# A change to a kernel

A Trainium2 kernel in raw Bass for eight cores. Each change is traced through the code before it is run; then its result is given, and at the end why.

## The inputs

From the reference program:

~~~python
kernel_name = 'mk_prb_d1_jaxref_1024_ab427d'
def setup_inputs(seed: int = 0):
    np.random.seed(seed)
    _w = jnp.asarray
    def _L0_attn_setup():
        import jax, jax.numpy as jnp
        import numpy as np
        import math
        D_MODEL = 1024
        EMB = 1024
        key = jax.random.key(seed)
        ks = jax.random.split(key, 9)
        s = 1.0 / math.sqrt(EMB)
        x = jax.random.normal(ks[0], (4, 2048, EMB), dtype=jnp.float32)
        W1 = jax.random.uniform(ks[1], (EMB, EMB), minval=-s, maxval=s)
        b1 = jax.random.uniform(ks[2], (EMB,), minval=-s, maxval=s)
        W2 = jax.random.uniform(ks[3], (EMB, EMB), minval=-s, maxval=s)
        b2 = jax.random.uniform(ks[4], (EMB,), minval=-s, maxval=s)
        W3 = jax.random.uniform(ks[5], (EMB, EMB), minval=-s, maxval=s)
        b3 = jax.random.uniform(ks[6], (EMB,), minval=-s, maxval=s)
        W4 = jax.random.uniform(ks[7], (EMB, EMB), minval=-s, maxval=s)
        b4 = jax.random.uniform(ks[8], (EMB,), minval=-s, maxval=s)
        return {'x': x, 'W1': W1, 'b1': b1, 'W2': W2, 'b2': b2, 'W3': W3, 'b3': b3, 'W4': W4, 'b4': b4}
    _L0_attn_in = _L0_attn_setup()
    def _L0_ffn_setup():
        import jax, jax.numpy as jnp
        import numpy as np
        OUT_FEATURES = 512
        IN_FEATURES = 512
        def _unfold_tt(G1, G2):
            W = jnp.einsum('abcd,cefg->abefdg', G1, G2)
            return W.reshape(OUT_FEATURES, IN_FEATURES)
        key = jax.random.key(seed)
        ks = jax.random.split(key, 5)
        std = np.sqrt(2.0 / IN_FEATURES).astype(np.float32)
        x = jax.random.normal(ks[0], (8, 4096, 2 * IN_FEATURES), dtype=jnp.float32)
        G1_R = jax.random.uniform(ks[1], (1, 32, 4, 32), jnp.float32, -std, std)
        G2_R = jax.random.uniform(ks[2], (4, 16, 1, 16), jnp.float32, -std, std)
        G1_I = jax.random.uniform(ks[3], (1, 32, 4, 32), jnp.float32, -std, std)
        G2_I = jax.random.uniform(ks[4], (4, 16, 1, 16), jnp.float32, -std, std)
        bias_real = jnp.zeros((OUT_FEATURES,), jnp.float32)
        bias_imag = jnp.zeros((OUT_FEATURES,), jnp.float32)
        return {'x': x, 'G1_R': G1_R, 'G2_R': G2_R, 'G1_I': G1_I, 'G2_I': G2_I, 'bias_real': bias_real, 'bias_imag': bias_imag}
    _L0_ffn_in = _L0_ffn_setup()
    _d = {
        "L0_attn_x": _L0_attn_in["x"],
        "L0_attn_W1": _L0_attn_in["W1"],
        "L0_attn_b1": _L0_attn_in["b1"],
        "L0_attn_W2": _L0_attn_in["W2"],
        "L0_attn_b2": _L0_attn_in["b2"],
        "L0_attn_W3": _L0_attn_in["W3"],
        "L0_attn_b3": _L0_attn_in["b3"],
        "L0_attn_W4": _L0_attn_in["W4"],
        "L0_attn_b4": _L0_attn_in["b4"],
        "L0_ffn_G1_R": _L0_ffn_in["G1_R"],
        "L0_ffn_G2_R": _L0_ffn_in["G2_R"],
        "L0_ffn_G1_I": _L0_ffn_in["G1_I"],
        "L0_ffn_G2_I": _L0_ffn_in["G2_I"],
        "L0_ffn_bias_real": _L0_ffn_in["bias_real"],
        "L0_ffn_bias_imag": _L0_ffn_in["bias_imag"],
    }
    _x0 = _d["L0_attn_x"]
    _d["L0_attn_x"] = jax.random.normal(jax.random.fold_in(jax.random.key(seed), 1), (8, 4096, 1024), dtype=_x0.dtype)
    del _x0
    return _d
~~~

## The kernel

This version passes the check below. Parts that the changes do not touch are left out, as marked.

~~~python
import numpy as np
import concourse.bass as bass
import concourse.mybir as mybir
from concourse.bass_utils import run_bass_kernel_spmd
from contextlib import ExitStack
F32 = mybir.dt.float32
BF16 = mybir.dt.bfloat16
AF = mybir.ActivationFunctionType
ALU = mybir.AluOpType
AX = mybir.AxisListType
D = 1024
NCORES = 8
SCALE = 0.03125
T = 4096
# ... lines 15 to 21 stand in the diff
    x_d = nc.dram_tensor("x", [T, D], F32, kind="ExternalInput").ap()
    w1_d = nc.dram_tensor("W1", [D, D], F32, kind="ExternalInput").ap()
    b1_d = nc.dram_tensor("b1", [D], F32, kind="ExternalInput").ap()
    w2_d = nc.dram_tensor("W2", [D, D], F32, kind="ExternalInput").ap()
    b2_d = nc.dram_tensor("b2", [D], F32, kind="ExternalInput").ap()
    w3_d = nc.dram_tensor("W3", [D, D], F32, kind="ExternalInput").ap()
    b3_d = nc.dram_tensor("b3", [D], F32, kind="ExternalInput").ap()
    w4_d = nc.dram_tensor("W4", [D, D], F32, kind="ExternalInput").ap()
    b4_d = nc.dram_tensor("b4", [D], F32, kind="ExternalInput").ap()
    g1r_d = nc.dram_tensor("G1R", [1, 32, 4, 32], F32, kind="ExternalInput").ap()
    g2r_d = nc.dram_tensor("G2R", [4, 16, 1, 16], F32, kind="ExternalInput").ap()
    g1i_d = nc.dram_tensor("G1I", [1, 32, 4, 32], F32, kind="ExternalInput").ap()
    g2i_d = nc.dram_tensor("G2I", [4, 16, 1, 16], F32, kind="ExternalInput").ap()
# ... lines 35 to 41 stand in the diff
    V = E(nc.sbuf_tensor("V", [128, NT, D], BF16))
    A = E(nc.sbuf_tensor("A", [128, 8, D], BF16))
    Wf = E(nc.sbuf_tensor("Wf", [128, 4, 1536], BF16))
    S = E(nc.sbuf_tensor("S", [128, 2048], F32))
    Et = E(nc.sbuf_tensor("Et", [128, 4096], BF16))
    ET = E(nc.sbuf_tensor("ET", [128, 2, 32, 128], BF16))
    GT = E(nc.sbuf_tensor("GT", [128, 8, 512], BF16))
    xr = E(nc.sbuf_tensor("xr", [128, 2, D], F32))
    cb = E(nc.sbuf_tensor("cb", [128, D], F32))
# ... lines 51 to 57 stand in the diff
    rstd = E(nc.sbuf_tensor("rstd", [128, NT], F32))
    nmr = E(nc.sbuf_tensor("nmr", [128, NT], F32))
    c2 = E(nc.sbuf_tensor("c2", [128, NT], F32))
    mx8 = E(nc.sbuf_tensor("mx8", [128, 8], F32))
    mxv = E(nc.sbuf_tensor("mxv", [128, 1], F32))
    mxr = E(nc.sbuf_tensor("mxr", [128, 1], F32))
    rraw = E(nc.sbuf_tensor("rraw", [128, 1], F32))
    rrow = E(nc.sbuf_tensor("rrow", [128, 1], F32))
    ngm = E(nc.sbuf_tensor("ngm", [128, 1], F32))
    r8 = E(nc.sbuf_tensor("r8", [128, 2, 2], F32))
# ... lines 68 to 79 stand in the diff
    bn2 = XS[:, 1, 96:112].bitcast(F32).rearrange("p (s n) -> p s n", s=4)
    vep = XS[:, 1, 112:120].bitcast(F32).unsqueeze(2)
    sd1 = XS[:, 1, 120:128].bitcast(F32).unsqueeze(2)
# ... lines 83 to 94 stand in the diff
    ring = E(nc.psum_tensor("ring", [128, 2048], F32))
    po = E(nc.psum_tensor("po", [128, 1024], F32))
    pf = E(nc.psum_tensor("pf", [128, 1024], F32))
# ... lines 98 to 127 stand in the diff
    def sq_xn(k):
        return 8 + k if k < AFOLD + 2 else 24 + k
    def sq_w2(m):
        return AFOLD + 10 + m
    def sq_w1(m):
# ... lines 133 to 173 stand in the diff
        e.dma_start(xr[:, 1, :], x_d[rows(1), :]).then_inc(d_xr[1], 16)
        for i in range(NT):
            if i == 0:
                e.wait_ge(s_vmm, NT)
            elif i >= 2:
                e.wait_ge(s_pv, i - 1)
            for h in (1, 0):
                e.wait_ge(s_exp, 2 * i + 2 - h)
                e.dma_start_transpose(
                    ET[:, i % 2, 16 * h:16 * h + 16, :],
                    Et[:, 2048 * h:2048 * (h + 1)]).then_inc(d_t[h], 16)
            if i >= 1:
                o = i - 1
                e.wait_ge(s_cmb, o + 1)
                e.dma_start(out_d[rows(o), :], xr[:, o % 2, :]).then_inc(d_out[o % 2], 16)
                if i + 1 < NT:
                    e.wait_ge(d_out[o % 2], 16 * (o // 2 + 1))
                    e.dma_start(xr[:, o % 2, :], x_d[rows(i + 1), :]
                                ).then_inc(d_xr[o % 2], 16)
        o = NT - 1
        for h in range(2):
            e.wait_ge(s_cmb, NT + h)
            e.dma_start(out_d[rows(o), h * 512:(h + 1) * 512],
                        xr[:, o % 2, h * 512:(h + 1) * 512]).then_inc(d_out[o % 2], 16)
        e.wait_ge(d_out[0], 16 * (NT // 2))
        e.wait_ge(d_out[1], 16 * (NT // 2 + 1))
    def gpsimd_program(e):
        e.memset(ident[:, :], 0.0).then_inc(s_id, 1)
        e.wait_ge(s_id, 1)
# ... lines 203 to 231 stand in the diff
        e.tensor_tensor(Wf[:, :, 512:1024], Wf[:, :, 512:1024], Wf[:, :, 0:512],
                        ALU.subtract).then_inc(s_wsum, 1)
        e.wait_ge(s_cbe, 2)
        for i in range(NT):
            if i == 0:
                e.wait_ge(s_pt[0], sq_xn(NT - 2) // 2 + 1)
                e.wait_ge(s_pt[1], sq_xn(NT - 1) // 2 + 1)
            else:
                e.wait_ge(s_k1, i)
            e.tensor_tensor(XS[:, :, :], XT[:, 0:4, rows(i)], XT[:, 4:8, rows(i)],
                            ALU.add).then_inc(s_xs, 1)
            e.wait_ge(s_rraw, i + 1)
            e.tensor_tensor(xr[:, i % 2, :], xr[:, i % 2, :], cb[:, :],
                            ALU.add).then_inc(s_cba, 1)
    def vector_program(e):
        def stats(k):
            s = k % 4
            e.wait_ge(d_xg[k % 3], 16 * (k // 3 + 1))
            e.bn_stats(bn6[:, s, 0:6], xg[k % 3][:, 0:512]).then_inc(s_bns, 1)
            e.bn_stats(bn6[:, s, 6:12], xg[k % 3][:, 512:1024]).then_inc(s_bns, 1)
            e.wait_ge(s_bns, 2 * k + 2)
            e.bn_aggr(bn2[:, s, :], bn6[:, s, :]).then_inc(s_bna, 1)
            e.wait_ge(s_bna, k + 1)
            e.tensor_scalar_add(vep[:, s, :], bn2[:, s, 1:2], 1e-5).then_inc(s_vep, 1)
        def shift(k):
            e.wait_ge(s_rstd, k + 1)
            e.tensor_scalar(nmr[:, k:k + 1], bn2[:, k % 4, 0:1], rstd[:, k:k + 1], -1.0,
                            ALU.mult, ALU.mult).then_inc(s_nmr, 1)
        def evict_xn(k):
            e.wait_ge(s_xtp, k + 1)
            e.tensor_copy(XT[:, :, rows(k)], pt[0]).then_inc(s_pt[0], 1)
        def step(k):
            if k + 3 < NT:
                shift(k + 3)
            if k + 2 < NT and k % 2 == 0:
# ... lines 267 to 303 stand in the diff
            e.wait_ge(s_w2tp, m + 1)
            e.tensor_copy(W2T[:, :, rows(m)], pt[0]).then_inc(s_pt[0], 1)
        e.wait_ge(s_w1tp, 1)
        e.tensor_copy(wring[0], pt[0]).then_inc(s_pt[0], 1)
        e.wait_ge(s_cm, 1)
        e.tensor_copy(cc[:, :], bank[3][:, 0:9]).then_inc(s_c, 1)
        for m in (2, 4, 6):
            e.wait_ge(s_w1tp, m + 1)
            e.wait_ge(s_am, m - 1)
            e.tensor_copy(wring[0], pt[0]).then_inc(s_pt[0], 1)
        e.wait_ge(s_ubm, 8)
        e.tensor_copy(ub[:, :], ring[:, 1024:2048]).then_inc(s_ub, 1)
        e.wait_ge(s_ub, 1)
# ... lines 317 to 322 stand in the diff
                        ALU.mult, ALU.add).then_inc(s_c2, 1)
        def add_k12(i):
            s = i % 2
            e.wait_ge(s_cba, i + 1)
            e.wait_ge(s_k2, i + 1)
            e.tensor_add(xr[:, s, 512:1024], xr[:, s, 512:1024], pf[:, 512:1024]
                         ).then_inc(s_add2, 1)
            e.wait_ge(s_k1, i + 1)
            e.wait_ge(s_add2, i + 1)
            both = xr[:, s, :].rearrange("p (h n) -> p h n", h=2)
            e.tensor_add(both, both, pf[:, 0:512].unsqueeze(1).broadcast_to([128, 2, 512])
                         ).then_inc(s_add1, 1)
        def sub_k3(i):
            s = i % 2
            e.wait_ge(s_k3, i + 1)
            e.wait_ge(s_add1, i + 1)
            e.tensor_sub(xr[:, s, 0:512], xr[:, s, 0:512], pf[:, 512:1024]
                         ).then_inc(s_add3, 1)
        def combine(o):
            e.wait_ge(s_exp, 2 * o + 2)
            e.reduce_sum(rsm[:, :], r8[:, o % 2, :], axis=AX.X).then_inc(s_rs, 1)
            e.wait_ge(s_rs, o + 1)
            e.reciprocal(rrv[:, :], rsm[:, :]).then_inc(s_rr, 1)
            e.wait_ge(s_rr, o + 1)
            e.wait_ge(s_add3, o + 1)
        e.wait_ge(s_nsc, 1)
        e.wait_ge(s_c2, 1)
        for i in range(NT):
            for tb in range(NTB):
                e.wait_ge(s_smm, NTB * i + tb + 1)
                e.reduce_max(mx8[:, tb:tb + 1], bank[tb % 4], axis=AX.X).then_inc(s_smx, 1)
                if tb == (6 if i == 1 else 2) and i >= 1:
                    sub_k3(i - 1)
                if tb == 6:
                    e.wait_ge(d_xr[i % 2], 16 * (i // 2 + 1))
                    e.scalar_tensor_tensor(junk[:, :], xr[:, i % 2, :], 1.0, ub[:, :],
                                           ALU.mult, ALU.mult,
                                           accum_out=rraw[:, :]).then_inc(s_rraw, 1)
                    e.wait_ge(s_rraw, i + 1)
                    e.tensor_scalar(rrow[:, :], rraw[:, :], rstd[:, i:i + 1],
                                    c2[:, i:i + 1], ALU.mult, ALU.add).then_inc(s_rrow, 1)
            e.wait_ge(s_smx, NTB * (i + 1))
            e.reduce_max(mxv[:, :], mx8[:, :], axis=AX.X).then_inc(s_mxc, 1)
            e.wait_ge(s_mxc, i + 1)
            e.wait_ge(s_rrow, i + 1)
            e.tensor_add(mxr[:, :], mxv[:, :], rrow[:, :]).then_inc(s_mxr, 1)
            e.wait_ge(s_mxr, i + 1)
            if i >= 1:
                e.wait_ge(s_exp, 2 * i)
            e.scalar_tensor_tensor(ngm[:, :], mxr[:, :], rrow[:, 0:1], nsc[:, :],
                                   ALU.subtract, ALU.mult).then_inc(s_ngm, 1)
            add_k12(i)
            if i >= 1:
                o = i - 1
                combine(o)
                e.wait_ge(s_pv, o + 1)
                e.scalar_tensor_tensor(xr[:, o % 2, :], po[:, :], rrv[:, 0:1],
                                       xr[:, o % 2, :], ALU.mult, ALU.add).then_inc(s_cmb, 1)
        o = NT - 1
        sub_k3(o)
        combine(o)
        for h in range(2):
            hs = slice(h * 512, (h + 1) * 512)
            e.wait_ge(s_pvl, h + 1)
            e.scalar_tensor_tensor(xr[:, o % 2, hs], po[:, hs], rrv[:, 0:1],
                                   xr[:, o % 2, hs], ALU.mult, ALU.add).then_inc(s_cmb, 1)
    def scalar_program(e):
        def ln_rstd(k):
            e.wait_ge(s_vep, k + 1)
            e.activation(sd1[:, k % 4, :], vep[:, k % 4, :], AF.Ln).then_inc(s_ln, 1)
            e.wait_ge(s_ln, k + 1)
            e.activation(rstd[:, k:k + 1], sd1[:, k % 4, :], AF.Exp,
                         scale=-0.5).then_inc(s_rstd, 1)
        def evict_xn(k):
            e.wait_ge(s_xtp, k + 1)
            e.activation(XT[:, :, rows(k)], pt[1], AF.Identity).then_inc(s_pt[1], 1)
        def evict_v(k):
            e.wait_ge(s_vmm, k + 1)
            e.activation(V[:, k, :], big[(k + 1) % 2][:, :], AF.Identity).then_inc(s_vev, 1)
        def step(k):
            if k >= 1 and k != AFOLD:
                evict_v(k - 1)
            if k + 2 < NT and k % 2 == 1:
                evict_xn(k + 2)
            if k + 4 < NT:
                ln_rstd(k + 4)
        def evict_g(g):
            for c in range(8):
# ... lines 411 to 437 stand in the diff
            step(k)
        evict_v(AFOLD - 1)
        for m in (1, 3, 5, 7):
            e.wait_ge(s_w2tp, m + 1)
            e.activation(W2T[:, :, rows(m)], pt[1], AF.Identity).then_inc(s_pt[1], 1)
        for m in (1, 3, 5, 7):
            e.wait_ge(s_w1tp, m + 1)
            if m >= 2:
                e.wait_ge(s_am, m - 1)
            e.activation(wring[1], pt[1], AF.Identity).then_inc(s_pt[1], 1)
            for n in (m - 1, m):
                e.wait_ge(s_am, n + 1)
                e.activation(A[:, n, :], big[(n + 1) % 2][:, :], AF.Identity).then_inc(s_ae, 1)
        for k in range(AFOLD, NT - 1):
            step(k)
            if k == NT - 2:
                evict_g(0)
        evict_v(NT - 2)
        evict_v(NT - 1)
        for i in range(NT):
            for tb in range(4):
                e.wait_ge(s_smx, NTB * i + tb + 1)
                if i >= 1 and tb == 0:
                    e.wait_ge(s_exp, 2 * i)
                e.activation(S[:, tb * 512:(tb + 1) * 512], bank[tb],
                             AF.Identity).then_inc(s_scp, 1)
            e.wait_ge(s_ngm, i + 1)
            if i >= 1:
                e.wait_ge(d_t[1], 16 * i)
            e.activation(Et[:, 2048:4096], ring[:, :], AF.Exp, bias=ngm[:, 0:1],
                         scale=SCALE, accum_out=r8[:, i % 2, 1:2]).then_inc(s_exp, 1)
            if i >= 1:
                e.wait_ge(d_t[0], 16 * i)
            e.wait_ge(s_scp, 4 * i + 4)
            e.activation(Et[:, 0:2048], S[:, :], AF.Exp, bias=ngm[:, 0:1],
                         scale=SCALE, accum_out=r8[:, i % 2, 0:1]).then_inc(s_exp, 1)
            if i % 4 == 3 and i + 1 < NT:
                evict_g(i // 4 + 1)
    def tensor_program(e):
        def group(q, src, done, m):
            if q >= 2:
                e.wait_ge(s_pt[q % 2], q // 2)
            for j in range(8):
                tp = e.transpose(pt[q % 2][:, j, :], src(j), ident[:, :])
            tp.then_inc(done, 1)
        def w3_tps(m):
            e.wait_ge(d_w3[m // 2], 16)
            group(m, lambda j: W3raw[:, m, rows(j)], s_w3tp, m)
        def xn_tps(k):
            e.wait_ge(s_lnap, k + 1)
            group(sq_xn(k), lambda j: xnn[k % 2][:, rows(j)], s_xtp, k)
        def w2_tps(m):
            group(sq_w2(m), lambda j: W2raw[:, m, rows(j)], s_w2tp, m)
        def w1_tps(m):
            group(sq_w1(m), lambda j: W1raw[:, m, rows(j)], s_w1tp, m)
        def v_tile(k):
# ... lines 494 to 502 stand in the diff
                e.wait_ge(s_vev, k - 1)
            for h in range(2):
                for j in range(8):
                    mm = e.matmul(big[(k + 1) % 2][:, h * 512:(h + 1) * 512],
                                  XT[:, j, rows(k)], W34[:, j, h * 512:(h + 1) * 512],
                                  start=(j == 0), stop=(j == 7))
            mm.then_inc(s_vmm, 1)
        def g_group(g):
            for c in range(8):
                if c >= 4:
                    e.wait_ge(s_gev, 8 * g + c - 3)
                elif g >= 1:
                    e.wait_ge(s_exp, 2 * (4 * g - 1) + 1)
                elif c == 0:
                    e.wait_ge(s_ae, 8)
                    e.wait_ge(s_pt[0], sq_xn(NT - 2) // 2 + 1)
                    e.wait_ge(s_pt[1], sq_xn(NT - 1) // 2 + 1)
                    e.wait_ge(s_ub, 1)
                for k in range(8):
                    mm = e.matmul(bank[c % 4], A[:, k, rows(c)],
# ... lines 523 to 577 stand in the diff
            q = sq_w1(m)
            e.wait_ge(s_pt[q % 2], q // 2 + 1)
            if m == 4:
                e.wait_ge(s_c, 1)
            for j in range(8):
                mm = e.matmul(ring[:, 1024 + m * 128:1024 + (m + 1) * 128],
                              b2rep[:, j, :], wring[m % 2][:, j, :],
                              start=(j == 0), stop=(j == 7))
            mm.then_inc(s_ubm, 1)
            if m < 2:
                e.wait_ge(s_vev, AFOLD - 1 + m)
            else:
                e.wait_ge(s_ae, m - 1)
            for h in range(2):
                for j in range(8):
                    mm = e.matmul(big[(m + 1) % 2][:, h * 512:(h + 1) * 512],
                                  wring[m % 2][:, j, :], W2T[:, j, h * 512:(h + 1) * 512],
                                  start=(j == 0), stop=(j == 7))
            mm.then_inc(s_am, 1)
            if m + 2 < 8:
                w1_tps(m + 2)
        for k in range(AFOLD, NT):
            if k + 2 < NT:
                xn_tps(k + 2)
            if k == NT - 2:
                g_group(0)
            v_tile(k)
        def scores(i, blocks):
            for tb in blocks:
                if tb == 0 and i % 4 == 0:
                    e.wait_ge(s_gev, 8 * (i // 4) + 8)
                if tb >= 4:
                    e.wait_ge(s_scp, 4 * i + tb - 3)
                elif tb == 0 and i % 4 != 0:
                    e.wait_ge(s_exp, 2 * (i - 1) + 1)
                for c in range(8):
                    mm = e.matmul(bank[tb % 4], GT[:, c, rows(i % 4)],
                                  XT[:, c, tb * 512:(tb + 1) * 512],
                                  start=(c == 0), stop=(c == 7))
                mm.then_inc(s_smm, 1)
        def ffn12(i):
            if i == 0:
                e.wait_ge(s_wsum, 2)
                e.wait_ge(s_vev, NT - 1)
            else:
                e.wait_ge(s_add3, i)
            for c in range(4):
                mm = e.matmul(pf[:, 512:1024], XT[:, c, rows(i)], Wf[:, c, 512:1024],
                              start=(c == 0), stop=(c == 3))
            mm.then_inc(s_k2, 1)
            e.wait_ge(s_xs, i + 1)
            if i >= 1:
                e.wait_ge(s_add1, i)
            for c in range(4):
                mm = e.matmul(pf[:, 0:512], XS[:, c, :], Wf[:, c, 0:512],
                              start=(c == 0), stop=(c == 3))
            mm.then_inc(s_k1, 1)
        def ffn3(i):
            e.wait_ge(s_add2, i + 1)
            for c in range(4):
                mm = e.matmul(pf[:, 512:1024], XT[:, 4 + c, rows(i)], Wf[:, c, 1024:1536],
                              start=(c == 0), stop=(c == 3))
            mm.then_inc(s_k3, 1)
        def values(i, h):
            if h == 1:
                if i == 0:
                    e.wait_ge(s_vev, NT)
                else:
                    e.wait_ge(s_cmb, i)
            e.wait_ge(d_t[h], 16 * (i + 1))
            for tj in range(16 * h, 16 * h + 16):
                for v in range(2):
                    mm = e.matmul(po[:, v * 512:(v + 1) * 512], ET[:, i % 2, tj, :],
                                  V[:, tj, v * 512:(v + 1) * 512],
                                  start=(tj == 16), stop=(tj == 15))
            if h == 0:
                mm.then_inc(s_pv, 1)
        for i in range(NT):
            scores(i, range(4))
            if i == 1:
# ... lines 658 to 670 left out
        for h in range(2):
            for tj in range(32):
                mm = e.matmul(po[:, h * 512:(h + 1) * 512], ET[:, 1, tj, :],
                              V[:, tj, h * 512:(h + 1) * 512],
                              start=(tj == 0), stop=(tj == 31))
            mm.then_inc(s_pvl, 1)
# ... lines 677 to 706 left out
~~~

## The check

Each version is built for the chip and then run in the instruction-level simulator with its race detector on. The run must end, and the outputs must be finite and agree with the reference within bounds. A version can fail by a data race, a semaphore race, a deadlock, NaN or inf, wrong values, a read of memory that it has not written, or a refusal by the build. The simulator fills memory that was never written with NaN and refuses most reads of bytes that still belong to an earlier tile. The race detector takes semaphore waits and drains, with what follows from them, as order. Queue order serves between TensorE's matmuls and transposes, except in the row-tile case below; on another engine it does not order a compute instruction's write after an earlier compute instruction's read, whatever the distance. It also counts as data races, when nothing orders them, two engines on one PSUM bank and 32-partition quadrant, reads included; two matmuls from different row tiles of one tiling mode into one bank and quadrant; and two Pool instructions in which different Q7 cores both read or both write the same 16 partitions, the cores being counted from each operand's start partition. A wait on an engine's compute instruction covers its earlier compute instructions. Most reads of SBUF or PSUM bytes last written under another tensor's name are refused, padding included.

## Change 1, to the kernel above

~~~diff
--- before.py
+++ after.py
@@ -15,7 +15,7 @@
 NT = T // 128
 NTB = T // 512
 NGRP = NT // 4
-AFOLD = 8
+AFOLD = 16
 def build_nc():
     nc = bass.Bass("TRN2", target_bir_lowering=False,
                    dynamic_dma_scratch_size=8192)
@@ -35,7 +35,6 @@
     br_d = nc.dram_tensor("brl", [512], F32, kind="ExternalInput").ap()
     bi_d = nc.dram_tensor("bim", [512], F32, kind="ExternalInput").ap()
     out_d = nc.dram_tensor("out", [T, D], F32, kind="ExternalOutput").ap()
-    scr_d = [nc.dram_tensor(f"scr{ri}", [1024, 256], BF16).ap() for ri in range(2)]
     es = ExitStack()
     E = es.enter_context
     XT = E(nc.sbuf_tensor("XT", [128, 8, T], BF16))
@@ -51,7 +50,7 @@
     ub = E(nc.sbuf_tensor("ub", [128, D], F32))
     XS = E(nc.sbuf_tensor("XS", [128, 4, 128], BF16))
     junk = E(nc.sbuf_tensor("junk", [128, D], BF16))
-    bc = E(nc.sbuf_tensor("bc", [128, 3, 8], BF16))
+    b1c = E(nc.sbuf_tensor("b1c", [128, 8], BF16))
     cc = E(nc.sbuf_tensor("cc", [128, 9], F32))
     su = E(nc.sbuf_tensor("su", [128, 1], F32))
     nsc = E(nc.sbuf_tensor("nsc", [128, 1], F32))
@@ -68,12 +67,15 @@
     rsm = E(nc.sbuf_tensor("rsm", [128, 1], F32))
     rrv = E(nc.sbuf_tensor("rrv", [128, 1], F32))
     xg = [S[:, 0:1024], S[:, 1024:2048], xr[:, 0, :]]
-    bias_in = xr[:, 1, :]
+    b4_in = xr[:, 1, :]
+    bias_in = GT[:, 0:4, :].rearrange("p a n -> p (a n)").bitcast(F32)
     W3raw = V[:, 8:16, :]
     W4raw = V[:, 16:24, :]
     W2raw = V[:, 24:32, :]
     W2T = V[:, 16:24, :]
     W1raw = A
+    W3T = XT[:, :, 3072:4096]
+    W4half = [W4raw[:, :, 0:512], W4raw[:, :, 512:1024]]
     W34 = ET[:, :, :, :].rearrange("p a b c -> p (a b c)").rearrange("p (k n) -> p k n", k=8)
     ident = XS[:, 0, :]
     bn6 = XS[:, 1, 0:96].bitcast(F32).rearrange("p (s n) -> p s n", s=4)
@@ -83,12 +85,22 @@
     xnn = [Et[:, 0:1024], Et[:, 1024:2048]]
     wring = [Et[:, 2048:3072].rearrange("p (j n) -> p j n", j=8),
              Et[:, 3072:4096].rearrange("p (j n) -> p j n", j=8)]
-    kst = [GT[:, 4 * ri:4 * ri + 4, :].rearrange("p a n -> p (a n)")
-           .rearrange("p (q n) -> p q n", q=8) for ri in range(2)]
-    gflat = Wf[:, :, :].rearrange("p a n -> p (a n)")
-    g1p = gflat[0:4, 0:4096].bitcast(F32).rearrange("p (ri n) -> p ri n", ri=2)
-    g2n = gflat[0:4, 4096:5120].bitcast(F32).rearrange("p (ri n) -> p ri n", ri=2)
-    g2p = gflat[0:4, 5120:6144].bitcast(F32).rearrange("p (ri n) -> p ri n", ri=2)
+    aflat = A[:, :, :].rearrange("p a n -> p (a n)").bitcast(F32)
+    g1e = [aflat[:, 512 * ri:512 * (ri + 1)].rearrange("p (q d g) -> p q d g", q=4, d=8)
+           for ri in range(2)]
+    g2e = [aflat[0:64, 1024 + 128 * ri:1152 + 128 * ri].rearrange("p (d g) -> p d g", d=8)
+           for ri in range(2)]
+    g1x = [aflat[:, 1280 + 512 * ri:1792 + 512 * ri].rearrange("p (q b c) -> p q b c", q=4, b=32)
+           for ri in range(2)]
+    g2x = [aflat[:, 2304 + 64 * ri:2368 + 64 * ri].rearrange("p (c e) -> p c e", c=4)
+           for ri in range(2)]
+    identF = aflat[:, 2432:2560]
+    g1n = [aflat[:, 2560 + 32 * ri:2592 + 32 * ri] for ri in range(2)]
+    g2n = [aflat[0:64, 2624 + 16 * ri:2640 + 16 * ri] for ri in range(2)]
+    bn8 = aflat[0:24, 2656:2784]
+    wacc, wtmp = [[XT[:, 2 * u + v, 1024:3072].bitcast(F32)
+                   .rearrange("p (q b e) -> p q b e", q=2, b=32) for u in range(2)]
+                  for v in range(2)]
     rep = ub[:, :].bitcast(BF16).rearrange("p (s j n) -> p s j n", s=2, j=8)
     b2rep = rep[:, 0]
     b3rep = rep[:, 1]
@@ -98,30 +110,38 @@
     bank = [ring[:, 512 * b:512 * (b + 1)] for b in range(4)]
     pt = [bank[b].bitcast(BF16).rearrange("p (j n) -> p j n", j=8) for b in range(2)]
     big = [po, pf]
+    obank = [po[:, 0:512], po[:, 512:1024], pf[:, 0:512], pf[:, 512:1024]]
+    fold = ([(8, 0)] + [(m, 0) for m in range(4)] + [(8, 1)] + [(m, 1) for m in range(4)]
+            + [(m, h) for m in range(4, 8) for h in range(2)])
+    gps = [bank[2], bank[3]]
+    g2ps = [pf[:, 512:576], pf[:, 576:640]]
+    bps = pf[:, 640:664]
     def sem(name):
         return E(nc.semaphore(name))
-    s_kron, s_w3tp, s_w34m, s_cbm = sem("kron"), sem("w3tp"), sem("w34m"), sem("cbm")
+    s_gtp, s_w3tp, s_w34m = sem("gtp"), sem("w3tp"), sem("w34m")
     s_xtp, s_vmm, s_w2tp, s_w1tp = sem("xtp"), sem("vmm"), sem("w2tp"), sem("w1tp")
     s_cm, s_am, s_ubm = sem("cm"), sem("am"), sem("ubm")
     s_gmm, s_smm, s_pv, s_pvl = sem("gmm"), sem("smm"), sem("pv"), sem("pvl")
     s_k1, s_k2, s_k3 = sem("k1"), sem("k2"), sem("k3")
     s_pt = [sem("pt0"), sem("pt1")]
-    s_g2p, s_kev, s_rep, s_cbe = sem("g2p"), sem("kev"), sem("rep"), sem("cbe")
+    s_idf, s_g1e, s_rep, s_cbe = sem("idf"), sem("g1e"), sem("rep"), sem("cbe")
+    s_wdv = sem("wdv")
     s_bns, s_bna, s_vep, s_nmr = sem("bns"), sem("bna"), sem("vep"), sem("nmr")
     s_c, s_ub, s_su, s_c2 = sem("c"), sem("ub"), sem("su"), sem("c2")
     s_smx, s_mxc, s_rraw, s_rrow = sem("smx"), sem("mxc"), sem("rraw"), sem("rrow")
     s_mxr, s_ngm, s_rs = sem("mxr"), sem("ngm"), sem("rs")
     s_add1, s_add2, s_add3 = sem("add1"), sem("add2"), sem("add3")
     s_rr, s_cmb = sem("rr"), sem("cmb")
-    s_kea, s_ln, s_rstd, s_w34e = sem("kea"), sem("ln"), sem("rstd"), sem("w34e")
+    s_g2e, s_g1x, s_g2x = sem("g2e"), sem("g1x"), sem("g2x")
+    s_ln, s_rstd, s_w34e = sem("ln"), sem("rstd"), sem("w34e")
     s_vev, s_ae, s_gev, s_scp, s_exp = sem("vev"), sem("ae"), sem("gev"), sem("scp"), sem("exp")
     s_id, s_nsc, s_lnap, s_wsum, s_cba = sem("id"), sem("nsc"), sem("lnap"), sem("wsum"), sem("cba")
-    s_xs = sem("xs")
+    s_xs, s_wpl = sem("xs"), sem("wpl")
     d_g, d_bb, d_bc = sem("d_g"), sem("d_bb"), sem("d_bc")
-    d_w4, d_w2, d_w1 = sem("d_w4"), sem("d_w2"), sem("d_w1")
+    d_w2, d_w1 = sem("d_w2"), sem("d_w1")
+    d_w4 = [sem("d_w4a"), sem("d_w4b")]
     d_w3 = [sem(f"d_w3{k}") for k in range(4)]
     d_xg = [sem(f"d_xg{k}") for k in range(3)]
-    d_scw, d_wf = sem("d_scw"), sem("d_wf")
     d_xr = [sem("d_xr0"), sem("d_xr1")]
     d_t = [sem("d_t0"), sem("d_t1")]
     d_out = [sem("d_out0"), sem("d_out1")]
@@ -133,41 +153,45 @@
         return AFOLD + 18 + m
     def rows(k):
         return slice(k * 128, (k + 1) * 128)
+    def weight_products(e, u, ri, qp, done, n):
+        ws = [128, 2, 32, 16]
+        qs = slice(2 * qp, 2 * qp + 2)
+        dst = (Wf[:, qs, 512 * ri:512 * (ri + 1)]
+               .rearrange("p q (b e) -> p q b e", b=32))
+        def product(out, c):
+            e.tensor_tensor(out, g1x[ri][:, qs, :, c].unsqueeze(3).broadcast_to(ws),
+                            g2x[ri][:, c, :].unsqueeze(1).unsqueeze(1).broadcast_to(ws),
+                            ALU.mult).then_inc(done, 1)
+        if n:
+            e.wait_ge(done, n)
+        product(wacc[u], 0)
+        for c in range(1, 4):
+            product(wtmp[u], c)
+            e.wait_ge(done, n + 2 * c)
+            e.tensor_tensor(wacc[u] if c < 3 else dst, wacc[u], wtmp[u], ALU.add
+                            ).then_inc(done, 1)
+            if c < 3:
+                e.wait_ge(done, n + 2 * c + 1)
     def sync_program(e):
-        e.dma_start(g1p[:, 0, :], bass.AP(
-            g1r_d.tensor, 0, [[32, 4], [128, 32], [1, 32]])).then_inc(d_g, 16)
-        e.dma_start(g1p[:, 1, :], bass.AP(
-            g1i_d.tensor, 0, [[32, 4], [128, 32], [1, 32]])).then_inc(d_g, 16)
-        e.dma_start(g2n[:, 0, :], bass.AP(
-            g2r_d.tensor, 0, [[256, 4], [1, 256]])).then_inc(d_g, 16)
-        e.dma_start(g2n[:, 1, :], bass.AP(
-            g2i_d.tensor, 0, [[256, 4], [1, 256]])).then_inc(d_g, 16)
+        for ri, (g1, g2) in enumerate(((g1r_d, g2r_d), (g1i_d, g2i_d))):
+            e.dma_start(g1n[ri], bass.AP(g1.tensor, 0, [[32, 128], [1, 32]])).then_inc(d_g, 16)
+            e.dma_start(g2n[ri], bass.AP(g2.tensor, 0, [[16, 64], [1, 16]])).then_inc(d_g, 16)
+        for s, b_d in enumerate((b1_d, b2_d, b3_d)):
+            e.dma_start(bn8[8 * s:8 * s + 8, :], bass.AP(b_d.tensor, 0, [[128, 8], [1, 128]])
+                        ).then_inc(d_bc, 16)
+        e.wait_ge(d_w3[2], 16)
         for k in range(3):
             e.dma_start(xg[k], x_d[rows(k), :]).then_inc(d_xg[k], 16)
-        e.dma_start(cb[:, :], bass.AP(b4_d.tensor, 0, [[0, 128], [1, 1024]])
-                    ).then_inc(d_bb, 16)
-        e.dma_start(bias_in[:, 0:512], bass.AP(br_d.tensor, 0, [[0, 128], [1, 512]])
-                    ).then_inc(d_bb, 16)
-        e.dma_start(bias_in[:, 512:1024], bass.AP(bi_d.tensor, 0, [[0, 128], [1, 512]])
-                    ).then_inc(d_bb, 16)
-        for ri in range(2):
-            e.wait_ge(s_kev, 4 * ri + 4)
-            e.wait_ge(s_kea, 4 * ri + 4)
-            e.dma_start(scr_d[ri].rearrange("(q p) n -> p q n", p=128),
-                        kst[ri]).then_inc(d_scw, 16)
         for k in range(3, NT):
             e.wait_ge(s_lnap, k - 2)
             e.dma_start(xg[k % 3], x_d[rows(k), :]).then_inc(d_xg[k % 3], 16)
-            if k >= 12 and k % 2 == 0 and k < 28:
-                ri, q = divmod((k - 12) // 2, 4)
-                if k == 12:
-                    e.wait_ge(d_scw, 32)
-                    e.wait_ge(s_kron, 16)
-                e.dma_start(
-                    Wf[:, q, ri * 512:(ri + 1) * 512]
-                    .rearrange("p (b e) -> p b e", b=32),
-                    bass.AP(scr_d[ri].tensor, q * 2048, [[16, 128], [8192, 32], [1, 16]])
-                ).then_inc(d_wf, 16)
+            if k == 24:
+                e.dma_start(b4_in, bass.AP(b4_d.tensor, 0, [[0, 128], [1, 1024]])
+                            ).then_inc(d_bb, 16)
+                e.dma_start(bias_in[:, 0:512], bass.AP(br_d.tensor, 0, [[0, 128], [1, 512]])
+                            ).then_inc(d_bb, 16)
+                e.dma_start(bias_in[:, 512:1024], bass.AP(bi_d.tensor, 0, [[0, 128], [1, 512]])
+                            ).then_inc(d_bb, 16)
         e.wait_ge(s_lnap, NT)
         e.dma_start(xr[:, 0, :], x_d[rows(0), :]).then_inc(d_xr[0], 16)
         e.wait_ge(s_cbe, 2)
@@ -203,29 +227,42 @@
         e.affine_select(out=ident[:, :], in_=ident[:, :],
                         compare_op=ALU.not_equal, fill=1.0, base=0,
                         pattern=[[-1, 128]], channel_multiplier=1).then_inc(s_id, 1)
-        e.dma_start(W4raw, w4_d.rearrange("(c p) n -> p c n", p=128)).then_inc(d_w4, 16)
-        for k in range(4):
-            e.dma_start(W3raw[:, 2 * k:2 * k + 2, :],
-                        w3_d[256 * k:256 * (k + 1), :]
-                        .rearrange("(c p) n -> p c n", p=128)).then_inc(d_w3[k], 16)
-        for s, b_d in enumerate((b1_d, b2_d, b3_d)):
-            e.dma_start(bc[:, s, :], bass.AP(b_d.tensor, 0, [[1, 128], [128, 8]]),
-                        allow_slow_non_contiguous=True).then_inc(d_bc, 16)
+        def load_w4(h):
+            e.dma_start(W4half[h], w4_d[:, 512 * h:512 * (h + 1)]
+                        .rearrange("(c p) n -> p c n", p=128)).then_inc(d_w4[h], 16)
+        def load_pair(dst, src, k, done):
+            e.dma_start(dst[:, 2 * k:2 * k + 2, :],
+                        src[256 * k:256 * (k + 1), :]
+                        .rearrange("(c p) n -> p c n", p=128)).then_inc(done, 16)
+        load_w4(0)
+        load_pair(W3raw, w3_d, 0, d_w3[0])
+        load_pair(W3raw, w3_d, 1, d_w3[1])
+        load_w4(1)
+        load_pair(W3raw, w3_d, 2, d_w3[2])
+        load_pair(W3raw, w3_d, 3, d_w3[3])
+        load_pair(W2raw, w2_d, 0, d_w2)
+        load_pair(W2raw, w2_d, 1, d_w2)
         e.memset(nsc[:, :], -SCALE).then_inc(s_nsc, 1)
+        e.wait_ge(s_g2x, 2)
+        e.wait_ge(s_g1x, 2)
+        weight_products(e, 1, 1, 1, s_wpl, 0)
         def ln_apply(k):
             e.wait_ge(s_nmr, k + 1)
             if k >= 2:
                 e.wait_ge(s_xtp, k - 1)
             e.tensor_scalar(xnn[k % 2], xg[k % 3], rstd[:, k:k + 1], nmr[:, k:k + 1],
                             ALU.mult, ALU.add).then_inc(s_lnap, 1)
-        ln_apply(0)
-        ln_apply(1)
-        e.dma_start(W2raw, w2_d.rearrange("(c p) n -> p c n", p=128)).then_inc(d_w2, 16)
-        e.dma_start(W1raw[:, :, :],
-                    w1_d.rearrange("(c p) n -> p c n", p=128)).then_inc(d_w1, 16)
-        for k in range(2, NT):
+        for k in range(NT):
             ln_apply(k)
-        e.wait_ge(d_wf, 128)
+            if k in (1, 3):
+                load_pair(W2raw, w2_d, 2 + k // 2, d_w2)
+            elif k in (5, 7, 9, 11):
+                if k == 5:
+                    e.wait_ge(s_wdv, 21)
+                    e.wait_ge(s_wpl, 7)
+                load_pair(W1raw, w1_d, (k - 5) // 2, d_w1)
+        e.wait_ge(s_wdv, 21)
+        e.wait_ge(s_wpl, 7)
         e.tensor_tensor(Wf[:, :, 1024:1536], Wf[:, :, 0:512], Wf[:, :, 512:1024],
                         ALU.add).then_inc(s_wsum, 1)
         e.wait_ge(s_wsum, 1)
@@ -267,37 +304,40 @@
                 evict_xn(k + 2)
             if k + 4 < NT:
                 stats(k + 4)
+        def evict_w3(m):
+            e.wait_ge(s_w3tp, m + 1)
+            e.tensor_copy(W3T[:, :, rows(m)], pt[0]).then_inc(s_pt[0], 1)
+        e.wait_ge(s_id, 2)
+        e.tensor_copy(identF, ident[:, :]).then_inc(s_idf, 1)
         e.wait_ge(d_g, 64)
-        e.tensor_copy(g2p[:, :, :].rearrange("p ri (g e) -> p ri g e", g=16),
-                      g2n[:, :, :].rearrange("p ri (e g) -> p ri g e", e=16)
-                      ).then_inc(s_g2p, 1)
-        for n in range(8):
-            ri, q = divmod(2 * n, 8)
-            e.wait_ge(s_kron, 2 * n + 1)
-            e.tensor_copy(kst[ri][:, q, :], bank[2][:, 0:256]).then_inc(s_kev, 1)
+        for ri in range(2):
+            e.tensor_copy(g1e[ri], g1n[ri].rearrange("p (q d) -> p q d", q=4)
+                          .unsqueeze(3).broadcast_to([128, 4, 8, 16])).then_inc(s_g1e, 1)
+        e.wait_ge(s_gtp, 3)
+        for ri in range(2):
+            e.tensor_copy(g2x[ri].rearrange("p c e -> p (c e)"), g2ps[ri]).then_inc(s_g2x, 1)
+        e.tensor_copy(b1c[:, :], bps[:, 0:8]).then_inc(s_rep, 1)
+        for s in range(2):
+            e.tensor_copy(rep[:, s], bps[:, 8 * s + 8:8 * s + 16].unsqueeze(2)
+                          .broadcast_to([128, 8, 128])).then_inc(s_rep, 1)
+        e.wait_ge(s_g2x, 2)
+        e.wait_ge(s_g1x, 1)
+        weight_products(e, 0, 0, 0, s_wdv, 0)
+        evict_w3(0)
+        evict_w3(2)
+        weight_products(e, 0, 0, 1, s_wdv, 7)
+        evict_w3(4)
+        evict_w3(6)
         stats(0)
         stats(1)
+        shift(0)
         stats(2)
-        shift(0)
         shift(1)
-        for m in (0, 2, 4, 6):
-            e.wait_ge(s_w3tp, m + 1)
-            if m >= 2:
-                e.wait_ge(s_w34m, m - 1)
-            e.tensor_copy(wring[0], pt[0]).then_inc(s_pt[0], 1)
-        e.wait_ge(d_bc, 48)
-        e.tensor_copy(b2rep, bc[:, 1, :].unsqueeze(2).broadcast_to([128, 8, 128])
-                      ).then_inc(s_rep, 1)
-        e.tensor_copy(b3rep, bc[:, 2, :].unsqueeze(2).broadcast_to([128, 8, 128])
-                      ).then_inc(s_rep, 1)
+        evict_xn(0)
+        shift(2)
         stats(3)
-        shift(2)
-        evict_xn(0)
-        e.wait_ge(d_bb, 48)
-        e.wait_ge(s_cbm, 1)
-        e.tensor_add(cb[:, :], cb[:, :], po[:, :]).then_inc(s_cbe, 1)
-        e.wait_ge(s_cbe, 1)
-        e.tensor_add(cb[:, :], cb[:, :], bias_in).then_inc(s_cbe, 1)
+        e.wait_ge(s_g1x, 2)
+        weight_products(e, 0, 1, 0, s_wdv, 14)
         for k in range(AFOLD):
             step(k)
         for m in (0, 2, 4, 6):
@@ -317,6 +357,11 @@
         e.reduce_sum(su[:, :], ub[:, :], axis=AX.X).then_inc(s_su, 1)
         for k in range(AFOLD, NT):
             step(k)
+        e.wait_ge(d_bb, 48)
+        e.wait_ge(s_w34e, 6)
+        e.tensor_add(cb[:, :], cb[:, :], b4_in).then_inc(s_cbe, 1)
+        e.wait_ge(s_cbe, 1)
+        e.tensor_add(cb[:, :], cb[:, :], bias_in).then_inc(s_cbe, 1)
         e.wait_ge(s_su, 1)
         e.wait_ge(s_nmr, NT)
         e.tensor_scalar(c2[:, :], nmr[:, :], su[:, 0:1], cc[:, 8:9],
@@ -411,27 +456,44 @@
                 e.wait_ge(s_gmm, 8 * g + c + 1)
                 if c == 0:
                     if g == 0:
-                        e.wait_ge(d_scw, 32)
+                        e.wait_ge(s_cbe, 2)
                         e.wait_ge(s_c, 1)
                     else:
                         e.wait_ge(s_smm, NTB * 4 * g)
                 e.activation(GT[:, c, :], bank[c % 4], AF.Identity,
                              bias=cc[:, c:c + 1]).then_inc(s_gev, 1)
-        for n in range(8):
-            ri, q = divmod(2 * n + 1, 8)
-            e.wait_ge(s_kron, 2 * n + 2)
-            e.activation(kst[ri][:, q, :], bank[3][:, 0:256], AF.Identity).then_inc(s_kea, 1)
+        def evict_w3(m):
+            e.wait_ge(s_w3tp, m + 1)
+            e.activation(W3T[:, :, rows(m)], pt[1], AF.Identity).then_inc(s_pt[1], 1)
+        def evict_w34(n0, n1):
+            for n in range(n0, n1):
+                m, h = fold[n]
+                hs = slice(512 * h, 512 * (h + 1))
+                e.wait_ge(s_w34m, n + 1)
+                e.activation(W34[:, m, hs] if m < 8 else cb[:, hs], obank[n % 4],
+                             AF.Identity).then_inc(s_w34e, 1)
+        e.wait_ge(d_g, 64)
+        for ri in range(2):
+            e.activation(g2e[ri], g2n[ri].unsqueeze(1).broadcast_to([64, 8, 16]),
+                         AF.Identity).then_inc(s_g2e, 1)
+        for ri in range(2):
+            e.wait_ge(s_gtp, ri + 1)
+            e.activation(g1x[ri].rearrange("p q b c -> p (q b c)"), gps[ri], AF.Identity
+                         ).then_inc(s_g1x, 1)
+        evict_w34(0, 1)
+        evict_w3(1)
+        evict_w34(1, 3)
+        evict_w3(3)
+        evict_w34(3, 8)
+        evict_w3(5)
+        evict_w34(8, 12)
+        evict_w3(7)
+        evict_w34(12, 14)
         ln_rstd(0)
+        evict_w34(14, 16)
         ln_rstd(1)
+        evict_w34(16, 18)
         ln_rstd(2)
-        for m in (1, 3, 5, 7):
-            e.wait_ge(s_w3tp, m + 1)
-            if m >= 2:
-                e.wait_ge(s_w34m, m - 1)
-            e.activation(wring[1], pt[1], AF.Identity).then_inc(s_pt[1], 1)
-            for n in (m - 1, m):
-                e.wait_ge(s_w34m, n + 1)
-                e.activation(W34[:, n, :], big[n % 2][:, :], AF.Identity).then_inc(s_w34e, 1)
         ln_rstd(3)
         evict_xn(1)
         for k in range(AFOLD):
@@ -494,9 +556,7 @@
             q = sq_xn(k)
             e.wait_ge(s_pt[q % 2], q // 2 + 1)
             if k == 0:
-                e.wait_ge(s_w34e, 8)
-            elif k == 1:
-                e.wait_ge(s_cbe, 1)
+                e.wait_ge(s_w34e, 18)
             elif k in (AFOLD, AFOLD + 1):
                 e.wait_ge(s_ae, k - AFOLD + 7)
             else:
@@ -523,55 +583,67 @@
                                   XT[:, k, g * 512:(g + 1) * 512],
                                   start=(k == 0), stop=(k == 7))
                 mm.then_inc(s_gmm, 1)
-        e.wait_ge(d_g, 64)
-        e.wait_ge(s_g2p, 1)
-        for n in range(16):
-            ri, q = divmod(n, 8)
-            if n >= 2:
-                e.wait_ge((s_kev, s_kea)[n % 2], n // 2)
-            e.matmul(bank[2 + n % 2][:, 0:256], g1p[:, ri, rows(q)], g2p[:, ri, :],
-                     start=True, stop=True).then_inc(s_kron, 1)
-        e.wait_ge(s_id, 2)
+        e.wait_ge(s_idf, 1)
+        for ri in range(2):
+            e.wait_ge(s_g1e, ri + 1)
+            for q in range(4):
+                mm = e.matmul(gps[ri][:, rows(q)],
+                              g1e[ri][:, q].rearrange("p d g -> p (d g)"), identF,
+                              start=True, stop=True)
+            mm.then_inc(s_gtp, 1)
+        e.wait_ge(s_g2e, 2)
+        for ri in range(2):
+            e.matmul(g2ps[ri], g2e[ri].rearrange("p d g -> p (d g)"), identF[0:64, 0:64],
+                     start=True, stop=True)
+        e.wait_ge(d_bc, 48)
+        e.matmul(bps, bn8, identF[0:24, 0:24], start=True, stop=True).then_inc(s_gtp, 1)
+        def fold34(n0, n1):
+            for n in range(n0, n1):
+                m, h = fold[n]
+                e.wait_ge(d_w4[h], 16)
+                if m < 8:
+                    e.wait_ge(s_pt[m % 2], m // 2 + 1)
+                else:
+                    e.wait_ge(s_rep, 3)
+                if n == 3:
+                    e.wait_ge(s_g2x, 2)
+                elif n >= 4:
+                    e.wait_ge(s_w34e, n - 3)
+                for j in range(8):
+                    mm = e.matmul(obank[n % 4],
+                                  W3T[:, j, rows(m)] if m < 8 else b3rep[:, j, :],
+                                  W4half[h][:, j, :], start=(j == 0), stop=(j == 7))
+                mm.then_inc(s_w34m, 1)
+        fold34(0, 1)
         w3_tps(0)
         w3_tps(1)
-        e.wait_ge(d_w4, 16)
-        for m in range(8):
-            e.wait_ge(s_pt[m % 2], m // 2 + 1)
-            if m >= 2:
-                e.wait_ge(s_w34e, m - 1)
-            for h in range(2):
-                for j in range(8):
-                    mm = e.matmul(big[m % 2][:, h * 512:(h + 1) * 512],
-                                  wring[m % 2][:, j, :], W4raw[:, j, h * 512:(h + 1) * 512],
-                                  start=(j == 0), stop=(j == 7))
-            mm.then_inc(s_w34m, 1)
-            if m + 2 < 8:
-                w3_tps(m + 2)
+        fold34(1, 3)
+        w3_tps(2)
+        w3_tps(3)
+        fold34(3, 8)
+        w3_tps(4)
+        w3_tps(5)
+        fold34(8, 12)
+        w3_tps(6)
+        w3_tps(7)
+        fold34(12, 18)
         xn_tps(0)
         xn_tps(1)
-        e.wait_ge(s_rep, 2)
-        e.wait_ge(s_w34e, 7)
-        for h in range(2):
-            for j in range(8):
-                mm = e.matmul(po[:, h * 512:(h + 1) * 512], b3rep[:, j, :],
-                              W4raw[:, j, h * 512:(h + 1) * 512],
-                              start=(j == 0), stop=(j == 7))
-        mm.then_inc(s_cbm, 1)
         for k in range(AFOLD):
             xn_tps(k + 2)
             v_tile(k)
-        e.wait_ge(d_w2, 16)
+        e.wait_ge(d_w2, 64)
         for m in range(8):
             w2_tps(m)
-        e.wait_ge(d_w1, 16)
+        e.wait_ge(d_w1, 64)
         w1_tps(0)
         w1_tps(1)
         for m in range(8):
             for j in range(8):
-                e.matmul(bank[3][:, m:m + 1], W2T[:, j, rows(m)], bc[:, 0, j:j + 1],
+                e.matmul(bank[3][:, m:m + 1], W2T[:, j, rows(m)], b1c[:, j:j + 1],
                          start=(j == 0), stop=(j == 7))
         for j in range(8):
-            mm = e.matmul(bank[3][:, 8:9], b2rep[:, j, :], bc[:, 0, j:j + 1],
+            mm = e.matmul(bank[3][:, 8:9], b2rep[:, j, :], b1c[:, j:j + 1],
                           start=(j == 0), stop=(j == 7))
         mm.then_inc(s_cm, 1)
         for m in range(8):
~~~

### Trace

1. Hunks in order.
 - `AFOLD` goes from 8 to 16.
 - `scr_d` is removed, and `bc` becomes `b1c`.
 - `b4_in` is `xr[:,1]`, `bias_in` moves to `GT`, `W3T` is `XT` columns 3072:4096, and `W4half` is added.
 - `kst` and `gflat` go. `g1e`…`bn8` are laid in `A`; `wacc`/`wtmp` lie in `XT` columns 1024:3072.
 - `obank`, `gps`, `g2ps` and `bps` name PSUM, `fold` lists the (m, h) pairs in order, and the semaphores are renamed.
 - `weight_products` is added. The sync and gpsimd loads are reordered and split.
 - Vector gets `evict_w3`, the expansions and a late `cb` sum. Scalar gets `g2e`, `g1x` and `evict_w34`. Tensor gets expansion matmuls and `fold34`.

2. AFOLD numbering. `sq_xn(0..17)` is 8..25, `sq_w2` is 26..33, `sq_w1` is 34..41 and `sq_xn(18)` is 42, so the sequence has no gap and parity is kept. `step(15)` covers `xn_tps(17)`; Vector evicts even tiles to 16 and Scalar odd tiles to 17. A-fold m=0 writes `big[1]` after `s_vev` 15, and tile 14 used `big[1]`. m=1 waits 16, for tile 15 in `big[0]`. v_tile 16 waits `s_ae` 7 (n=6, also `big[1]`), and v_tile 17 waits 8. These agree.

3. V aliasing. Tiles 8..15 now overwrite `W3raw` before the A fold. v_tile(0) waits `s_w34e` 18, after every W3 transpose. `W2T` (V 16:24) overwrites W4 only after `s_w2tp`, which follows `fold34` on TensorE, whose matmuls complete in order. V 24:32 keeps W2 until after the A fold.

4. Layout of `A`. In fp32 words the pieces are g1e 0:1024, g2e 1024:1280, g1x 1280:2304, g2x 2304:2432, identF 2432:2560, g1n to 2624, g2n to 2656 and bn8 to 2784, inside 4096. None overlap. Each is written before it is read: `d_g` 64 is four DMAs, `d_bc` 48 is three, and PE waits `s_idf`, `s_g1e`, `s_g2e` and `d_bc`.

5. Are the expansion values right? g1n row b*4+c, column d; g1e repeats each d over 16 g. The matmul against `identF` gives out[p, b*4+c] = G1[b,c,8q+p//16], which matches g1x "q b c". g2n row c*16+e gives g2x[p,c,e] = G2[c,e,p%16]. The product summed over c lands at column b*16+e, input row (8q+p//16)*16+p%16, which is the `abefdg` order. For biases, row 8s+j yields column 8s+j, as `bc` had it. Each matmul pairs fp32 with fp32, with K 128, 64 or 24 on both operands. All three start at partition 0, so no two of these are row tiles at different positions.

6. `weight_products` counts. From n=0: product 1; product 2, wait 2, add 3, wait 3; product 4, wait 4, add 5, wait 5; product 6, wait 6, add 7. That is seven per call, so Vector's calls start at 0, 7 and 14 and end at 21, and Pool ends at 7. Overwriting `wtmp` waits for the add that read it, and `wacc` in the next call waits `n`. The q-pairs (0,0), (0,1), (1,0) and (1,1) cover Wf once. Operands have three free dimensions: 2, 32, 16. Pool touches only SBUF.

7. Can XT scratch meet a normalized tile? `evict_xn(8)` on Vector writes 1024 onward. It needs `s_xtp` 9, which needs `s_lnap` 9, issued by Pool after its products; that orders Pool's `wacc[1]`. Vector's own final products had `s_nmr` ticks after them that feed the same chain, and `evict_xn(9)` on Scalar gets the same ordering through `s_nmr` 10. W3T is overwritten from tile 24, after `fold34` has ended in PE order.

8. W1 load over the scratch. Pool waits `s_wdv` 21 and `s_wpl` 7 at k=5. Vector's tick 21 follows its `s_gtp` 3 wait, which covers all PE reads of g1e, g2e, bn8 and identF. Could Pool's wait cycle? Vector's last product call needs only `s_g1x` 2 and stands before `step(0)`; Pool at k=3 needs `shift(3)` from step 0, later than those products. No cycle.

9. PSUM. gps uses banks 2 and 3. Scalar reads bank 2 after `s_gtp` 1 while PE writes bank 3 or pf. g2ps and bps share `obank[3]`, and Vector reads them after `s_gtp` 3. Fold n=3 names only `s_g2x`, so are the bps reads covered? Fold n=0 is (8,0) and waits `s_rep` 3, the last of those reads, before anything later on PE. For n≥4, `s_w34e` n−3 frees `obank[n%4]`. v_tile(1) lost its `s_cbe` wait, but `s_w34e` 18 at k=0 freed po, and the cb sum no longer reads PSUM.

10. Fold interleave for deadlock. PE: fold 0, tps 0,1, fold 1–2, tps 2,3, fold 3–7, tps 4,5, fold 8–11, tps 6,7, fold 12–17. Scalar: evict 0, w3(1), evict 1–2, w3(3), evict 3–7, w3(5), evict 8–11, w3(7), evict 12–13. Fold 10 (4,0) needs `s_pt[0]` 3, and Vector gives `evict_w3(4)` with no later dependence. Fold 12 (5,0) needs `s_pt[1]` 3, given before evict 8. Fold 16 (7,0) needs `s_pt[1]` 4, given by w3(7). `ln_rstd(0)` needs `stats(0)`, reached after `evict_w3(6)`. `shift(0)` comes before `stats(2)`, and Scalar's `ln_rstd(2)` waits for that. `evict_xn(0)` needs lnap 1, which needs only nmr 1 and Pool's products. `stats(3)` needs the xg reload after lnap 1. All advance.

11. Slot reuse on Vector. `stats(4)` overwrites bn slot 0, read by `shift(0)`. Queue order does not serve there. The `d_xg[1]` 32 wait follows lnap 2, hence nmr 2, which covers it.

12. Late biases. At k=24 three DMAs give `d_bb` 48. `xr[:,1]` has no earlier user; its x reload waits `s_cbe` 2. GT is written by `evict_g(0)` only after `s_cbe` 2. Scalar blocks there at k=30, but Vector's last needs are `ln_rstd(31)` from Scalar's step 27 and xtp 31 from PE's k=28, so the sum is reached. cb halves are fold 0 and 5, hence `s_w34e` 6.

13. DMA semaphores. W2 and W1 each use four loads, and PE waits the full 64, so partial increments cannot mislead. W2 pairs are 0, 1, 2, 3 and W1 pairs 0..3. Each W4 half has its own semaphore, in line with the DMA page of the Trainium skill, which asks for the full count before data is trusted. The two `rep` copies go to `ub`; its final write follows `s_ubm` 8, after all readers.

14. Weighing. No fault was found in values, ordering or counts. The riskiest new access is fold n=3 overwriting bps in `obank[3]`, closed by `e.wait_ge(s_rep, 3)` at n=0; next is scratch in XT, closed by the lnap chain. What remains is a builder objection to the small fp32 matmuls of K=64 and K=24, for which nothing printed gives cause. The forecast is a pass.

Verdict before the run: it passes the check (chance of passing: 87 in 100).

### Result

The version passed the check.

## Why change 1 passed

A near version failed with a data race:

~~~text
PsumBankConflict: PSUM bank conflict (core 0): DVE READ(pf) and the earlier Activation READ(pf) both use PSUM bank 7, partitions 0-31, and nothing orders them: the earlier instruction is Activation instruction #5 and engine DVE is only synchronized with Activation instructions through #2.
Prior Instruction I-9593 : ACT Activation out=[dt.float32@A_set+2304:[[4096, 128], [1, 64]]] in=[dt.float32@pf_set+512:[[1024, 128], [1, 64]], 0, 1, 0] func=ActivationFunctionType.Identity  update:S[gx]++1
Current Instruction I-683 : DVE TensorCopy out=[dt.bfloat16@b1c_set:[[8, 128], [1, 8]]] in=[dt.float32@pf_set+640:[[1024, 128], [1, 8]]]  update:S[rep]++1
~~~

From that version to this one:

~~~diff
--- before.py
+++ after.py
@@ -133,5 +133,5 @@
     s_add1, s_add2, s_add3 = sem("add1"), sem("add2"), sem("add3")
     s_rr, s_cmb = sem("rr"), sem("cmb")
-    s_g2e, s_gx = sem("g2e"), sem("gx")
+    s_g2e, s_g1x, s_g2x = sem("g2e"), sem("g1x"), sem("g2x")
     s_ln, s_rstd, s_w34e = sem("ln"), sem("rstd"), sem("w34e")
     s_vev, s_ae, s_gev, s_scp, s_exp = sem("vev"), sem("ae"), sem("gev"), sem("scp"), sem("exp")
@@ -244,5 +244,6 @@
         load_pair(W2raw, w2_d, 1, d_w2)
         e.memset(nsc[:, :], -SCALE).then_inc(s_nsc, 1)
-        e.wait_ge(s_gx, 4)
+        e.wait_ge(s_g2x, 2)
+        e.wait_ge(s_g1x, 2)
         weight_products(e, 1, 1, 1, s_wpl, 0)
         def ln_apply(k):
@@ -314,9 +315,12 @@
                           .unsqueeze(3).broadcast_to([128, 4, 8, 16])).then_inc(s_g1e, 1)
         e.wait_ge(s_gtp, 3)
+        for ri in range(2):
+            e.tensor_copy(g2x[ri].rearrange("p c e -> p (c e)"), g2ps[ri]).then_inc(s_g2x, 1)
         e.tensor_copy(b1c[:, :], bps[:, 0:8]).then_inc(s_rep, 1)
         for s in range(2):
             e.tensor_copy(rep[:, s], bps[:, 8 * s + 8:8 * s + 16].unsqueeze(2)
                           .broadcast_to([128, 8, 128])).then_inc(s_rep, 1)
-        e.wait_ge(s_gx, 4)
+        e.wait_ge(s_g2x, 2)
+        e.wait_ge(s_g1x, 1)
         weight_products(e, 0, 0, 0, s_wdv, 0)
         evict_w3(0)
@@ -333,4 +337,5 @@
         shift(2)
         stats(3)
+        e.wait_ge(s_g1x, 2)
         weight_products(e, 0, 1, 0, s_wdv, 14)
         for k in range(AFOLD):
@@ -475,9 +480,5 @@
             e.wait_ge(s_gtp, ri + 1)
             e.activation(g1x[ri].rearrange("p q b c -> p (q b c)"), gps[ri], AF.Identity
-                         ).then_inc(s_gx, 1)
-        e.wait_ge(s_gtp, 3)
-        for ri in range(2):
-            e.activation(g2x[ri].rearrange("p c e -> p (c e)"), g2ps[ri], AF.Identity
-                         ).then_inc(s_gx, 1)
+                         ).then_inc(s_g1x, 1)
         evict_w34(0, 1)
         evict_w3(1)
@@ -606,5 +607,5 @@
                     e.wait_ge(s_rep, 3)
                 if n == 3:
-                    e.wait_ge(s_gx, 4)
+                    e.wait_ge(s_g2x, 2)
                 elif n >= 4:
                     e.wait_ge(s_w34e, n - 3)
~~~

The tightest place is PSUM bank 7 on partitions 0-31, which holds both `g2ps = [pf[:, 512:576], pf[:, 576:640]]` and `bps = pf[:, 640:664]`. The bytes are disjoint, but two engines on one bank and quadrant conflict even when both only read. That rule is stated by the check and by the PSUM page of the Trainium skill.

In the near version Scalar copied `g2ps[ri]` out after `e.wait_ge(s_gtp, 3)`. Vector copied `bps[:, 0:8]` after its own `s_gtp` 3. Both hung on one PE increment, with no edge between them. The message names that pair: I-9593, an Activation reading `pf_set+512`, and I-683, a DVE TensorCopy reading `pf_set+640`.

Here `e.tensor_copy(g2x[ri].rearrange("p c e -> p (c e)"), g2ps[ri]).then_inc(s_g2x, 1)` runs on Vector, in front of the `bps` copies. One engine therefore does all these reads. The next writer of the bank is fold n=3 into `obank[3]`. It is held by `e.wait_ge(s_g2x, 2)` and, earlier on PE, by `e.wait_ge(s_rep, 3)` at n=0. The split counters let each consumer wait for the copies it uses. The first Vector products wait `s_g1x` 1, and `e.wait_ge(s_g1x, 2)` guards those with `ri` 1.

On a chip. No chip run of this version is shown, and a pass in the simulator leaves that open.

The trace in hindsight. The forecast was right. Step 9 decided it: "g2ps and bps share `obank[3]`, and Vector reads them after `s_gtp` 3". That places both regions in one bank and one engine on both, which is the fact the near version lacked. The step used it for the overwrite by fold n=3 and did not ask about a second reader. The last step likewise ranked that overwrite first, while the near run shows the Scalar and Vector reads as the fragile pair. The pass settles for this check the open doubt about fp32 matmuls of K=64 and K=24. No step rested on left-out lines.

To carry over. When small PSUM results are packed into one bank and copied out by several instructions, check by bank and quadrant which engine does each copy. Two reads on different engines released by the same semaphore value still conflict, even on disjoint columns.
